# A change to a kernel

A Trainium2 kernel in raw Bass. Each change is traced through the code before it is run; then its result is given, and at the end why.

## The inputs

The reference program's inputs, by name, type and shape:

~~~text
x: float32 [6250, 128]
src: int32 [100000]
dst: int32 [100000]
edge_attr_16: float32 [100000, 16]
edge_type_8: int32 [100000]
edge_weight1: float32 [100000, 1]
L0_gnn_W_l: float32 [128, 128]
L0_gnn_b_l: float32 [128]
L0_gnn_W_r: float32 [128, 128]
L1_gnn_weight: float32 [8, 128, 128]
L1_gnn_bias: float32 [128]
L2_gnn_W: float32 [5, 256, 256]
L2_gnn_w_ih: float32 [768, 256]
L2_gnn_w_hh: float32 [768, 256]
L2_gnn_b_ih: float32 [768]
L2_gnn_b_hh: float32 [768]
L2_gnn_l0_w: float32 [256, 384]
L2_gnn_l0_b: float32 [256]
L2_gnn_l1_w: float32 [128, 256]
L2_gnn_l1_b: float32 [128]
L3_gnn_eW1: float32 [272, 128]
L3_gnn_eb1: float32 [128]
L3_gnn_eW2: float32 [128, 128]
L3_gnn_eb2: float32 [128]
L3_gnn_nW1: float32 [256, 128]
L3_gnn_nb1: float32 [128]
L3_gnn_nW2: float32 [128, 128]
L3_gnn_nb2: float32 [128]
~~~

## The kernel

This version passes the check below. Parts that the changes do not touch are left out, as marked.

~~~python
from contextlib import ExitStack
import concourse.bass as bass
from concourse import mybir
F32 = mybir.dt.float32
I32 = mybir.dt.int32
ALU = mybir.AluOpType
ACT = mybir.ActivationFunctionType
AX = mybir.AxisListType
D = 128
LANES = 125
TILES = 50
NODES = LANES * TILES
PAIRS = TILES // 2
# ... lines 14 to 17 left out
SLOT = 128
# ... lines 19 to 25 left out
HALF = 4
GROUP = 16
RING = 32
CHUNKS = -(-((EDGES + TILES * (SLOT - 1)) // SLOT) // RING) * RING
TURNS = CHUNKS // RING
# ... lines 31 to 36 left out
CREDIT = 8
# ... lines 38 to 46 left out
STATE = 2 * D
GATES = 3 * STATE
# ... lines 49 to 51 left out
    def __init__(self, eng, sem, start=0):
        self.eng, self.sem, self.done = eng, sem, start
# ... lines 54 to 59 left out
        self.count, self.unroll, self.before, self.after = count, unroll, before, after
# ... lines 61 to 74 left out
    def wait(self, eng, sem, i, off, per=1):
# ... lines 76 to 82 left out
    def sem(name):
        made.append(nc.alloc_semaphore(name))
        return made[-1]
# ... lines 86 to 95 left out
        x2=dram("x2", (NODES, D)),
        rel=dram("rel", (NODES * RELS, D)),
        state=[dram("state0", (NODES, STATE)), dram("state1", (NODES, STATE))],
# ... lines 99 to 103 left out
        sem = semaphores(nc, c)
# ... lines 105 to 126 left out
def sort_edges(nc, K, T, scattered, src, dst, edge_attr, edge_type, edge_weight):
    with ExitStack() as c:
        def sb(name, shape, dt=F32):
            return c.enter_context(nc.sbuf_tensor(name, shape, dt))
        sem = semaphores(nc, c)
        L, C = SLOT, COLS
        FIVE = 5
# ... lines 134 to 139 left out
        spare_i, spare, off_tile = sb("spare_i", [L, C], I32), sb("spare", [L, C]), sb("off_tile", [L, C])
        bucket = sb("bucket", [L, C])
        lane = [sb("dst_lane", [L, C]), sb("src_lane", [L, C])]
        row = [sb("dst_row", [L, C]), sb("src_row", [L, C])]
# ... lines 144 to 155 left out
        first, end, last = sb("first", [128, TILES]), sb("end", [128, TILES]), sb("last", [128, TILES])
# ... lines 157 to 166 left out
        cleared, keys_in, rest_in, attr_in = sem("cleared"), sem("keys_in"), sem("rest_in"), sem("attr_in")
# ... lines 168 to 175 left out
        passed, issued = sem("passed"), sem("issued")
# ... lines 177 to 413 left out
    return bass.RuntimeValue.of_register_unchecked(eng.to_reg(value)).with_bounds(min_val=low, max_val=high)
class Turn:
    def __init__(self, eng, rnd, i, rounds=1):
        self.eng, self.i = eng, i
        self.first = i if isinstance(i, int) else None
        total = rounds * (TURNS + 2)
        turn, two, pair = rnd * TURNS + i, rnd * TILES + 2 * i, rnd * PAIRS + i
        if not isinstance(turn, int):
            turn, two, pair = (held(eng, v, 0, k * total) for v, k in ((turn, 1), (two, 2), (pair, 1)))
        self.turn, self.two, self.pair = turn, two, pair
    def chunks(self, more=0):
        return self.first is None or self.first * RING + more < CHUNKS
    def has(self, b, back=0):
        return self.first is None or 0 <= 2 * self.first + b - LAG - back < TILES
    def place(self, b, back=0):
        return self.two + (b - LAG - back)
    def place_in_round(self, b, back=0):
        return 2 * self.i + (b - LAG - back)
    def half(self, h):
        return self.turn * (2 * GROUP // HALF) + h
    def chunk(self, r):
        return self.turn * RING + r
    def column(self, r, n):
        return bass.ds(self.i * RING + r, n)
def turns(eng, rnd, body, rounds=1):
# ... lines 439 to 449 left out
PE, DVE, ACTE, SPE = (mybir.EngineType.PE, mybir.EngineType.DVE, mybir.EngineType.Activation, mybir.EngineType.SP)
def columns_of_places(nc, eng, kind, K, turn, b, table="slot_col1", high=(TILES - 1) * SLOT):
    now, back = turn.has(b), turn.has(b, 1)
# ... lines 453 to 462 left out
        def sem(n):
            return make(f"{name}_{n}")
# ... lines 465 to 468 left out
        self.added = sem("added")
# ... lines 470 to 492 left out
class Late:
    def __init__(self, K, T, loaded, done):
        self.K, self.T, self.loaded, self.done = K, T, loaded, done
        self.read, self.at = 0, 0
    def load(self, sp, n):
        if self.read > 0:
            sp.wait_ge(self.done, 16 * self.read)
        sp.dma_start(self.K["late_rec"][:, 0:n, :].rearrange("p c w -> p (c w)"),
                     self.T["late"][:, self.read * REC2:(self.read + n) * REC2]).then_inc(self.loaded, 16)
        self.read += n
    def scatter(self, pool, n, nth):
        pool.wait_ge(self.loaded, 16 * nth)
        for c in range(n):
            pool.indirect_dma_start(
                out=self.T["slots2"],
# ... lines 508 to 514 stand in the diff
    else:
        pe.wait_ge(scaled, turn.half(h + 1))
    pe.wait_ge(S.added, turn.chunk((h - 1) * HALF) + CREDIT)
    for k in range(HALF):
# ... lines 519 to 530 stand in the diff
                      K["rec"][:, cols, 1:2].to_broadcast([128, HALF, LANES]), ALU.is_equal).then_inc(S.onehot, 1)
def build_first(dve, K, S):
    for q in range(AHEAD):
        build_onehots(dve, K, S, q, slice(q * HALF, (q + 1) * HALF))
def add_half(nc, dve, K, S, prod, turn, h, added_to):
    cols = numbers_of(nc, dve, DVE, K["chunk_col1"], turn.i * RING + h * HALF, HALF, (TILES - 1) * SLOT)
    dve.wait_ge(S.summed, turn.half(h + 1) + CREDIT)
    for k in range(HALF):
        dve.wait_ge(S.added, turn.chunk(h * HALF + k) + CREDIT)
        into, of = added_to(cols[k], prod[h % 2 * 2 + k // 2][:, k % 2 * STATE:k % 2 * STATE + STATE])
# ... lines 541 to 544 left out
    def sb(n, shape, dt=F32):
        return c.enter_context(nc.sbuf_tensor(f"{name}_{n}", shape, dt))
    make = semaphores(nc, c)
    def sem(n):
        return make(f"{name}_{n}")
    def bank(n):
        return c.enter_context(nc.psum_tensor(f"{name}_{n}", [128, 512], F32))
# ... lines 552 to 560 left out
        self.passed = sem("moment_passed")
    def moments(self, dve, y, n):
        step = Steps(dve, self.moment_step, n)
# ... lines 564 to 571 left out
        step = Steps(dve, self.scale_step, n)
# ... lines 573 to 575 left out
def layer0(nc, K, T, late, x, w_l, b_l, w_r, rel_weight):
    c, sb, sem, bank = phase(nc, "l0")
    with c:
# ... lines 579 to 581 left out
        xs, x1 = sb("xs", [LANES, D]), sb("x1", [LANES, D])
# ... lines 583 to 587 left out
        prod = [bank(f"prod{q}") for q in range(4)]
        trs, out_ps, rel_ps = bank("trs"), bank("out_ps"), [bank(f"rel_ps{q}") for q in range(2)]
        both_ps, x1t_ps = trs[:, 0:2 * SLOT].rearrange("p (k n) -> p k n", k=2), trs[:, 2 * SLOT:3 * SLOT]
        S = GatherSems(sem, "g")
        loaded, ones_set, zeroed = sem("loaded"), sem("ones_set"), sem("zeroed")
        mean_step, mean_ok, sum_step, square_ok, length_ok = (
            sem(n) for n in ("mean_step", "mean_ok", "sum_step", "square_ok", "length_ok"))
        cleared, xs_ok, o_ok, x1_kept = sem("cleared"), sem("xs_ok"), sem("o_ok"), sem("x1_kept")
        both_ps_ok, both_ok, out_ok, length_step, y_ok, x1_ok = (
            sem(n) for n in ("both_ps_ok", "both_ok", "out_ok", "length_step", "y_ok", "x1_ok"))
        x1t_ps_ok, x1t_ok, rel_ps_ok, rel_ok, stored = (
            sem(n) for n in ("x1t_ps_ok", "x1t_ok", "rel_ps_ok", "rel_ok", "stored"))
        block = c.enter_context(nc.Block())
        agg, state = K["agg"], K["state"]
        ahalves = halves_of(agg)
        FIRST = D // 2 + 1
        def sums(col, n=FIRST):
# ... lines 605 to 635 left out
        def _(pe):
            pe.sem_inc(S.summed, CREDIT)
            pe.wait_ge(ones_set, 2)
            def body(turn):
                for b in range(2):
                    now, back = columns_of_places(nc, pe, PE, K, turn, b)
                    for n in range(4):
# ... lines 643 to 661 left out
                        if n == 2 and now is not None:
                            pe.wait_ge(both_ok, turn.place(b) + 1)
                            pe.matmul(out_ps[0:LANES, 0:D], both_t[:, 0, 0:LANES], wl[:], start=True, stop=False)
                            pe.matmul(out_ps[0:LANES, 0:D], both_t[:, 1, 0:LANES], wr[:], start=False, stop=False)
# ... lines 666 to 672 stand in the diff
            def body(turn):
                for b in range(2):
                    now, back = columns_of_places(nc, act, ACTE, K, turn, b)
# ... lines 676 to 748 left out
class GatedWeights:
    def __init__(self, sb, sem, bank, K, w_ih, w_hh, b_ih, b_hh, l0_w, l1_w):
        self.K, self.biases = K, (b_ih, b_hh)
        self.plan = (("w_ih", w_ih, K["w_ih_t"]), ("w_hh", w_hh, K["w_hh_t"]), ("l0_w", l0_w, K["l0_t"]),
                     ("l1_w", l1_w, K["l1_t"]))
        self.raw, self.jobs = [], []
        for name, w, t in self.plan:
# ... lines 756 to 758 left out
            else:
                raw = sb(name, [128, rows, w.shape[1]])[:]
            self.raw.append(raw)
            for k in range(cols):
                for q in range(0, rows, 4):
# ... lines 764 to 778 stand in the diff
            if n >= 2:
                pe.wait_ge(self.tr_used, n - 1)
            for j, block in enumerate(blocks):
                last = pe.transpose(self.tr[n % 2][:, j * 128:(j + 1) * 128], block, self.K["ident"][:])
            last.then_inc(self.tr_ok, 1)
    def keep(self, act):
        for n, (blocks, dst) in enumerate(self.jobs):
            act.wait_ge(self.tr_ok, n + 1)
# ... lines 787 to 795 stand in the diff
        bias_all = sb("bias_all", [LANES, D])
        y, x2 = sb("y", [LANES, D]), sb("x2", [LANES, 2, D])
# ... lines 798 to 809 stand in the diff
            return agg[0:LANES, bass.ds(col, D)]
        @block.sync
        def _(sp):
            sp.dma_start(bias_all[:], bias.rearrange("(a f) -> a f", a=1).to_broadcast([LANES, D]))\
                .then_inc(loaded, 16)
# ... lines 815 to 841 left out
        def _(pe):
            pe.sem_inc(S.summed, CREDIT)
# ... lines 844 to 857 stand in the diff
        def _(act):
# ... lines 859 to 865 left out
            def body(turn):
                for b in range(2):
                    now, _ = columns_of_places(nc, act, ACTE, K, turn, b)
                    for n in range(4):
# ... lines 870 to 872 left out
                        if n == 1 and now is not None:
                            norm.deviation(act, K, turn.place(b))
# ... lines 875 to 882 stand in the diff
        @block.vector
        def _(dve):
            def body(turn):
                for b in range(2):
                    now, _ = columns_of_places(nc, dve, DVE, K, turn, b)
                    for n in range(4):
# ... lines 889 to 898 left out
                        if n == 1 and now is not None:
# ... lines 900 to 902 left out
                            norm.scaled(dve, x2[:, odd, :], y[:], turn.place(b)).then_inc(x2_ok, 1)
            dve.memset(zero_rows[:], 0.0).then_inc(zeros_made, 1)
            dve.sem_inc(S.added, CREDIT)
            build_first(dve, K, S)
            dve.wait_ge(loaded, 16)
            turns(dve, 0, body)
            gated.add_biases(dve)
# ... lines 910 to 951 stand in the diff
                sp.dma_start(b0[:], l0_b.rearrange("(q p) -> p q", p=128)).then_inc(loaded, 16)
            sp.dma_start(b1[:], l1_b.rearrange("(a f) -> a f", a=1).to_broadcast([LANES, D])).then_inc(loaded, 16)
            for k in range(2):
                sp.dma_start(w_edge[:, k, :], e_w1[k * D:(k + 1) * D, :]).then_inc(loaded, 16)
            sp.dma_start(b_edge[:], e_b1.rearrange("(a f) -> a f", a=1)).then_inc(loaded, 16)
            x2_rows, col_rows = (T[n].rearrange("(p t) f -> p t f", p=LANES) for n in ("x2", "xcol"))
            def weight(rnd):
                if rnd > 0:
                    sp.wait_ge(wt_ok, rnd)
                sp.dma_start(raw[:], w[rnd].rearrange("(s p) m -> p s m", p=128)).then_inc(raw_in, 16)
            weight(0)
            for rnd in range(LAST):
                into = T["state"][(rnd + 1) % 2].rearrange("(p t) w -> p t w", p=LANES)
                def body(turn):
                    for b in range(2):
# ... lines 967 to 973 stand in the diff
                late.load(sp, LATE_ROUND)
                turns(sp, rnd, body, rounds)
            def last_body(turn):
                for b in range(2):
                    odd = (b + 1) % 2
                    if turn.has(b, -1):
# ... lines 980 to 983 left out
                        sp.dma_start(xs[:, even, :], x2_rows[:, bass.ds(tile, 1), :].rearrange("p t f -> p (t f)"))\
                            .then_inc(xs_in[even], 16)
                    if turn.has(b, 1):
                        even = 1 - odd
                        tile = numbers_of(nc, sp, SPE, K["slot_tile1"], turn.place_in_round(b, 1), 1, TILES - 1)[0]
                        sp.wait_ge(proj_ok, turn.place_in_round(b, 1) + 1)
# ... lines 990 to 995 stand in the diff
        @block.gpsimd
        def _(pool):
            for rnd in range(rounds):
                table = T["state"][rnd % 2]
                if rnd > 0:
                    for q in range(2):
                        pool.wait_ge(stored[q], rnd * STORED + 16)
                gather_rows(pool, K, S, table, STATE, rnd)
# ... lines 1004 to 1016 stand in the diff
                    for m in range(2):
                        last = pe.transpose(rest[:, (m * 2 + s) * 128:(m * 2 + s + 1) * 128],
                                            raw[:, s, m * 128:(m + 1) * 128], K["ident"][:])
                last.then_inc(tr_ok, 1)
                pe.wait_ge(wt_ok, rnd + 1)
                for s in range(2):
                    for h in range(2):
                        for m in range(2):
                            last = pe.matmul(combined[2 * s + h][:, 0:GATES // 2], wt[:, m, s * 128:(s + 1) * 128],
                                             K["w_ih_t"][:, m, h * GATES // 2:(h + 1) * GATES // 2],
                                             start=(m == 0), stop=(m == 1))
# ... lines 1028 to 1043 stand in the diff
                    for b in range(2):
# ... lines 1045 to 1059 stand in the diff
                round_of(rnd)
            combine(LAST)
            def last_body(turn):
                for b in range(2):
                    now, back = columns_of_places(nc, pe, PE, K, turn, b)
# ... lines 1065 to 1083 stand in the diff
                            pe.matmul(proj_ps[0:LANES, 0, :], v, w_edge[:, 0, :], start=True, stop=False)
                            pe.matmul(proj_ps[0:LANES, 0, :], K["ones"][0:1, 0:LANES], b_edge[:],
# ... lines 1086 to 1116 stand in the diff
                        last = act.copy(w_comb[:, s, h * GATES // 2:(h + 1) * GATES // 2],
                                        combined[2 * s + h][:, 0:GATES // 2])
                last.then_inc(comb_ok, 1)
# ... lines 1120 to 1140 stand in the diff
                        now, _ = columns_of_places(nc, act, ACTE, K, turn, b)
                        odd = (b + 1) % 2
                        for n in range(4):
                            stage_next(act, K, S, 0, turn, 4 * b + n)
# ... lines 1145 to 1154 stand in the diff
            def last_body(turn):
                for b in range(2):
                    now, back = columns_of_places(nc, act, ACTE, K, turn, b)
                    odd = (b + 1) % 2
# ... lines 1159 to 1216 stand in the diff
                    for n in range(4):
                        if turn.chunks():
                            add_half(nc, dve, K, S, prod, turn, 4 * b + n, into)
                        if now is not None:
                            gate(turn, n, b, now)
            dve.sem_inc(S.added, CREDIT)
# ... lines 1223 to 1225 left out
            with dve.Fori(0, LAST) as rnd:
                turns(dve, rnd, body, rounds)
                dve.wait_ge(cleared, rnd * TILES + TILES)
            def last_body(turn):
                for b in range(2):
                    now, _ = columns_of_places(nc, dve, DVE, K, turn, b)
                    odd = (b + 1) % 2
# ... lines 1233 to 1250 stand in the diff
    with c:
        HALVES = CHUNKS // HALF
        W = HALF * D
# ... lines 1254 to 1263 left out
        pre1, hid, hid_t = sb("pre1", [128, W]), sb("hid", [128, 2, W]), sb("hid_t", [D, 2, HALF * SLOT])
# ... lines 1265 to 1269 left out
        onehot_ps, slots_ps, hid_ps, hid_t_ps, msg_ps, sum_ps = (
            bank(n) for n in ("onehot_ps", "slots_ps", "hid_ps", "hid_t_ps", "msg_ps", "sum_ps"))
        loaded, zeroed = sem("loaded"), sem("zeroed")
        slots_in = [sem(f"slots_in{q}") for q in range(DEEP)]
        idx_ok, issued, onehot_ok = sem("idx_ok"), sem("issued"), sem("onehot_ok")
        tr_ps_ok, tr_ok = sem("tr_ps_ok"), sem("tr_ok")
        hid_ps_ok, pre1_ok, hid_ok = sem("hid_ps_ok"), sem("pre1_ok"), sem("hid_ok")
        hid_t_ps_ok, hid_t_ok = sem("hid_t_ps_ok"), sem("hid_t_ok")
        msg_ps_ok, pre2_ok, msg_ok = sem("msg_ps_ok"), sem("pre2_ok"), sem("msg_ok")
        sum_ok, added = sem("sum_ok"), sem("added")
        hidn_ps_ok, hidn_ok, yn_ps_ok, y_step = sem("hidn_ps_ok"), sem("hidn_ok"), sem("yn_ps_ok"), sem("y_step")
        x4_ok, stored = sem("x4_ok"), [sem("stored0"), sem("stored1")]
# ... lines 1282 to 1284 left out
        sums = K["state"]
        line = Pipeline(HALVES, DEEP, LEAD, 4 * NODE_LAG - 1)
        number, exists, wait_half, run = line.number, line.exists, line.wait, line.run
        def place(i, off, n, back=0):
            k = off // 4 - NODE_LAG - back
            if off % 4 != n or (i is None and not 0 <= k < TILES):
                return None
            return k if i is None else i * (DEEP // 4) + k
# ... lines 1293 to 1424 left out
            def step(i, off):
                if exists(i, off + 3):
                    q = (off + 3) % FETCH
                    wait_slots(act, i, off + 3)
                    wait_half(act, pre1_ok, i, off - 1)
                    act.copy(idx[:, q * HALF:(q + 1) * HALF], slots[:, (off + 3) % DEEP, :, 0]).then_inc(idx_ok, 1)
                if exists(i, off + 1):
                    b = (off + 1) % 2
                    wait_half(act, tr_ps_ok, i, off + 1)
                    wait_half(act, hid_ps_ok, i, off - 1)
                    act.copy(onehot_t[:, b, :], onehot_ps[0:LANES, :])
                    act.copy(slots_t[:, b, :], slots_ps[0:HALF * REC2, 0:SLOT]).then_inc(tr_ok, 1)
                if exists(i, off - 1):
                    wait_half(act, hid_t_ps_ok, i, off - 1)
                    wait_half(act, msg_ps_ok, i, off - 3)
                    act.copy(hid_t[:, (off - 1) % 2, :], hid_t_ps[:]).then_inc(hid_t_ok, 1)
                if exists(i, off):
                    wait_half(act, pre1_ok, i, off)
                    wait_half(act, hid_t_ps_ok, i, off - 2)
                    act.activation(hid[:, off % 2, :], pre1[:], ACT.Silu).then_inc(hid_ok, 1)
                if exists(i, off - 2):
                    wait_half(act, pre2_ok, i, off - 2)
                    wait_half(act, sum_ok, i, off - 4)
                    act.activation(msg[:, off % 2, :], pre2[:], ACT.Silu).then_inc(msg_ok, 1)
                k = place(i, off, 0, 1)
                if k is not None:
                    norm.deviation(act, K, k)
                k = place(i, off, 1)
                if k is not None:
                    act.wait_ge(hidn_ps_ok, k + 1)
                    if i is not None or k > 0:
                        act.wait_ge(yn_ps_ok, k)
                    act.activation(hidn[:, 0:LANES], hidn_ps[:, 0:LANES], ACT.Silu, bias=b1n[:]).then_inc(hidn_ok, 1)
# ... lines 1458 to 1512 left out
def gnn(nc, x, src, dst, edge_attr_16, edge_type_8, edge_weight1, L0_gnn_W_l, L0_gnn_b_l, L0_gnn_W_r,
# ... lines 1514 to 1516 left out
    with ExitStack() as c:
        K = {}
# ... lines 1519 to 1535 left out
        with ExitStack() as g:
            def scoped(*specs):
                for name, shape, *dt in specs:
                    K[name] = g.enter_context(nc.sbuf_tensor(name, shape, *(dt or [F32])))
# ... lines 1540 to 1546 stand in the diff
        edge_mlp(nc, K, T, late, sems("edge_row_in", FETCH), L3_gnn_eW1, L3_gnn_eW2, L3_gnn_eb2,
# ... lines 1548 to 1571 left out
~~~

## The check

Each version is built for the chip and then run in the instruction-level simulator with its race detector on. The run must end, and the outputs must be finite and agree with the reference within bounds. A version can fail by a data race, a semaphore race, a deadlock, NaN or inf, wrong values, a read of memory that it has not written, or a refusal by the build. The simulator fills memory that was never written with NaN and refuses most reads of bytes that still belong to an earlier tile.

## Change 1, to the kernel above

~~~diff
--- before.py
+++ after.py
@@ -508,7 +508,7 @@
                 out_offset=bass.IndirectOffsetOnAxis(ap=self.K["late_row"][:, self.at + c:self.at + c + 1], axis=0),
                 in_=self.K["late_rec"][:, c, :], in_offset=None).then_inc(self.done, 16)
         self.at += n
-def sum_half(pe, K, S, prod, turn, h, width, by_row, scaled=None):
+def sum_half(pe, K, S, prod, turn, h, width, scaled=None):
     pe.wait_ge(S.onehot, turn.half(h + 1))
     if scaled is None:
         pe.wait_ge(S.row_in[h], turn.turn * (16 * HALF) + 16 * HALF)
@@ -519,12 +519,7 @@
         r = h * HALF + k
         p = prod[h % 2 * 2 + k // 2][:, k % 2 * STATE:k % 2 * STATE + STATE]
         oh = K["onehot"][:, h % ONEHOTS, k, :]
-        if by_row:
-            last = pe.matmul(p[0:LANES, 0:width], oh, K["rows"][:, r, 0:width], start=True, stop=True)
-        else:
-            for s in range(2):
-                last = pe.matmul(p[:, s * SLOT:s * SLOT + LANES], K["rows"][:, r, s * D:(s + 1) * D], oh,
-                                 start=True, stop=True)
+        last = pe.matmul(p[0:LANES, 0:width], oh, K["rows"][:, r, 0:width], start=True, stop=True)
     last.then_inc(S.summed, 1)
 def build_onehots(dve, K, S, q, cols):
     dve.tensor_tensor(K["onehot"][:, q], K["iota_row"][:, None, 0:LANES].to_broadcast([128, HALF, LANES]),
@@ -666,7 +661,7 @@
                             pe.matmul(out_ps[0:LANES, 0:D], K["ones"][0:1, 0:LANES], bl[:], start=False, stop=True)\
                                 .then_inc(out_ok, 1)
                         if turn.chunks():
-                            sum_half(pe, K, S, prod, turn, 4 * b + n, D + 2, True)
+                            sum_half(pe, K, S, prod, turn, 4 * b + n, D + 2)
             turns(pe, 0, body)
         @block.scalar
         def _(act):
@@ -764,15 +759,15 @@
                     n = min(4, rows - q)
                     self.jobs.append(([raw[:, q + j, k * 128:(k + 1) * 128] for j in range(n)],
                                       t[:, k, q * 128:(q + n) * 128]))
-        self.b_raw = [sb("b_ih", [128, 6]), sb("b_hh", [128, 6])]
+        spare = K["rows"][0:1, :, D:STATE]
+        self.b_raw = [spare[:, k * (GATES // D):(k + 1) * (GATES // D), :] for k in range(2)]
         self.tr = [bank("tr0"), bank("tr1")]
         self.loaded, self.tr_ok, self.tr_used = sem("w_loaded"), sem("w_tr_ok"), sem("w_tr_used")
     def load(self, nc, sp):
         for (name, w, t), r in zip(self.plan, self.raw):
             sp.dma_start(r, w.rearrange("(q p) k -> p q k", p=128)).then_inc(self.loaded, 16)
-        with nc.allow_non_contiguous_dma(reason="a few biases by partition"):
-            for b, r in zip(self.biases, self.b_raw):
-                sp.dma_start(r[:], b.rearrange("(q p) -> p q", p=128)).then_inc(self.loaded, 16)
+        for b, r in zip(self.biases, self.b_raw):
+            sp.dma_start(r, b.rearrange("(a q f) -> a q f", a=1, f=D)).then_inc(self.loaded, 16)
     def transpose(self, pe):
         pe.wait_ge(self.loaded, 16 * 6)
         for n, (blocks, _) in enumerate(self.jobs):
@@ -787,9 +782,11 @@
             act.copy(dst, self.tr[n % 2][:, 0:len(blocks) * 128]).then_inc(self.tr_used, 1)
     def add_biases(self, dve):
         dve.wait_ge(self.loaded, 16 * 6)
-        dve.tensor_tensor(self.K["b_rz"][:], self.b_raw[0][:, 0:4], self.b_raw[1][:, 0:4], ALU.add)
-        dve.tensor_copy(self.K["b_n"][:, 0, :], self.b_raw[0][:, 4:6])
-        dve.tensor_copy(self.K["b_n"][:, 1, :], self.b_raw[1][:, 4:6])
+        rz, n = 2 * STATE // D, GATES // D
+        row = self.K["b_row"][:].rearrange("a (q f) -> a q f", f=D)
+        dve.tensor_tensor(row[:, 0:rz, :], self.b_raw[0][:, 0:rz, :], self.b_raw[1][:, 0:rz, :], ALU.add)
+        dve.tensor_copy(row[:, rz:n, :], self.b_raw[0][:, rz:n, :])
+        dve.tensor_copy(row[:, n:n + STATE // D, :], self.b_raw[1][:, rz:n, :])
 def layer1(nc, K, T, late, bias, w_ih, w_hh, b_ih, b_hh, l0_w, l1_w):
     c, sb, sem, bank = phase(nc, "l1")
     with c:
@@ -798,12 +795,11 @@
         zero_rows = sb("zero_rows", [LANES, TILES // 5, D])
         norm = Norm(sb, sem)
         prod = [bank(f"prod{q}") for q in range(4)]
-        tr = bank("tr")
         S = GatherSems(sem, "g")
         gated = GatedWeights(sb, sem, bank, K, w_ih, w_hh, b_ih, b_hh, l0_w, l1_w)
         loaded, zeros_made, zeroed, scaled = sem("loaded"), sem("zeros_made"), sem("zeroed"), sem("scaled")
         sum_step, y_ok, cleared = sem("sum_step"), sem("y_ok"), sem("cleared")
-        x2_ok, tr_ok, kept, stored = sem("x2_ok"), sem("tr_ok"), sem("kept"), [sem("stored0"), sem("stored1")]
+        x2_ok, kept, stored = sem("x2_ok"), sem("kept"), [sem("stored0"), sem("stored1")]
         block = c.enter_context(nc.Block())
         agg, state = K["agg"], K["state"]
         def sums(col):
@@ -844,14 +840,8 @@
             def body(turn):
                 for b in range(2):
                     for n in range(4):
-                        if n == 2 and turn.has(b):
-                            pe.wait_ge(x2_ok, turn.place(b) + 1)
-                            if turn.has(b, 1):
-                                pe.wait_ge(kept, turn.place(b))
-                            pe.transpose(tr[:, 0:LANES], x2[:, (b + 1) % 2, :], K["ident"][0:LANES, 0:LANES])\
-                                .then_inc(tr_ok, 1)
                         if turn.chunks():
-                            sum_half(pe, K, S, prod, turn, 4 * b + n, D, True, scaled=scaled)
+                            sum_half(pe, K, S, prod, turn, 4 * b + n, D, scaled=scaled)
             gated.transpose(pe)
             turns(pe, 0, body)
         @block.scalar
@@ -875,8 +865,8 @@
                             act.copy(sums(now), K["zeros"][0:LANES, 0:D])
                             act.copy(state[:, bass.ds(now + WIDE, SLOT)], K["zeros"][:, 0:SLOT]).then_inc(cleared, 1)
                         if n == 2 and now is not None:
-                            act.wait_ge(tr_ok, turn.place(b) + 1)
-                            act.copy(state[:, bass.ds(now, LANES)], tr[:, 0:LANES]).then_inc(kept, 1)
+                            act.wait_ge(x2_ok, turn.place(b) + 1)
+                            act.copy(state[0:LANES, bass.ds(now, D)], x2[:, (b + 1) % 2, :]).then_inc(kept, 1)
             stage_first(act, K, S, 2, 0)
             gated.keep(act)
             turns(act, 0, body)
@@ -910,42 +900,48 @@
 def layer2(nc, K, T, late, w, l0_b, l1_b, e_w1, e_b1, rounds):
     c, sb, sem, bank = phase(nc, "l2")
     with c:
-        raw, wt = sb("w_raw", [128, 2, STATE]), sb("w_t", [128, 2, STATE])
-        gr, gz, u, ng, dd, new = (sb(n, [128, 2, SLOT]) for n in ("gr", "gz", "u", "ng", "dd", "new"))
+        raw, vt = sb("w_raw", [128, 2, STATE]), sb("vt", [128, 4, SLOT])
+        wt = vt[:].rearrange("p (m s) n -> p m (s n)", m=2)
+        gates_rz, u, dd = (sb(n, [LANES, w_]) for n, w_ in (("rz", 2 * STATE), ("u", STATE), ("dd", STATE)))
+        ng, v_rows = u, gates_rz
         row = sb("row", [LANES, 2, STATE])
         b0, b1 = sb("b0", [128, 2]), sb("b1", [LANES, D])
         w_edge, b_edge = sb("w_edge", [D, 2, D]), sb("b_edge", [1, D])
-        xs, xt, hid = sb("xs", [LANES, 2, D]), sb("xt", [D, SLOT]), sb("hid", [D, 2, SLOT])
+        last_t, hid = sb("last_t", [D, 3, SLOT]), sb("hid", [D, 2, SLOT])
         y, x3, x3t = sb("y", [LANES, D]), sb("x3", [LANES, 2, D]), sb("x3t", [D, SLOT])
-        colrow = sb("colrow", [LANES, 2, D])
+        xs, colrow = (raw[0:LANES, k, :].rearrange("p (q f) -> p q f", q=2) for k in range(2))
         norm = Norm(sb, sem)
         prod = [bank(f"prod{q}") for q in range(4)]
-        rh, nz, trs, rest = bank("rh"), bank("nz"), bank("trs"), bank("rest")
+        rz_ps, nn_ps, trs, rest = bank("rz_ps"), bank("nn_ps"), bank("trs"), bank("rest")
         S = GatherSems(sem, "g")
         raw_in, tr_ok, wt_ok, prod_ok, comb_ok = (
             sem(n) for n in ("w_raw_in", "w_tr_ok", "w_t_ok", "w_prod_ok", "w_comb_ok"))
-        rh_ps, nz_ps = sem("rh_ps"), sem("nz_ps")
-        r_ok, z_ok, u_step, u_ok, n_ok = sem("r_ok"), sem("z_ok"), sem("u_step"), sem("u_ok"), sem("n_ok")
+        passed = sem("added_passed")
+        v_ok, vt_ps_ok, vt_ok, rz_ps_ok, nn_ps_ok = sem("v_ok"), sem("vt_ps_ok"), sem("vt_ok"), sem("rz_ps_ok"), sem("nn_ps_ok")
+        rz_ok, u_step, u_ok, n_ok = sem("rz_ok"), sem("u_step"), sem("u_ok"), sem("n_ok")
         new_step, new_ok, kept, cleared = sem("new_step"), sem("new_ok"), sem("kept"), sem("cleared")
-        rows_ps_ok, row_ok, stored = sem("rows_ps_ok"), sem("row_ok"), [sem("stored0"), sem("stored1")]
+        stored = [sem("stored0"), sem("stored1")]
         loaded, xs_in = sem("loaded"), [sem("xs_in0"), sem("xs_in1")]
-        xt_ps_ok, xt_ok, hid_ps_ok, hid_ok, y_ps_ok, y_step = (
-            sem(n) for n in ("xt_ps_ok", "xt_ok", "hid_ps_ok", "hid_ok", "y_ps_ok", "y_step"))
+        last_ps_ok, last_ok, hid_ps_ok, hid_ok, y_ps_ok, y_step = (
+            sem(n) for n in ("last_ps_ok", "last_ok", "hid_ps_ok", "hid_ok", "y_ps_ok", "y_step"))
         x3_ok, x3t_ps_ok, x3t_ok, proj_ps_ok, proj_ok = (
             sem(n) for n in ("x3_ok", "x3t_ps_ok", "x3t_ok", "proj_ps_ok", "proj_ok"))
         x3_kept, col_out = sem("x3_kept"), [sem("col_out0"), sem("col_out1")]
         block = c.enter_context(nc.Block())
         state, agg = halves_of(K["state"]), halves_of(K["agg"])
-        w_comb, w_hh = K["w_comb"], K["w_hh_t"]
-        r_b, h_b, n_b, z_b = (b[:, k * STATE:(k + 1) * STATE].rearrange("p (s n) -> p s n", s=2)
-                              for b, k in ((rh, 0), (rh, 1), (nz, 0), (nz, 1)))
-        xt_ps, x3t_ps, y_ps = (trs[:, k * SLOT:(k + 1) * SLOT] for k in range(3))
+        w_comb, w_hh, b_row = K["w_comb"], K["w_hh_t"], K["b_row"]
+        RZ = 2 * STATE
+        vt_ps = trs[:].rearrange("p (k n) -> p k n", k=4)
+        x3t_ps = rest[:, 0:SLOT]
         hid_ps, proj_ps = (rest[:, k * STATE:(k + 1) * STATE].rearrange("p (s n) -> p s n", s=2) for k in range(2))
-        combined = [rh, nz, trs, rest]
+        y_ps = rest[:, STATE:STATE + D]
+        combined = [rz_ps, nn_ps, trs, rest]
         LAST = rounds - 1
         STORED = 16 * PAIRS
-        def nodes(col):
-            return bass.ds(col, LANES)
+        def tile_rows(area, col):
+            return area[0:LANES, :, bass.ds(col, D)]
+        def halved(a):
+            return a.rearrange("p (s n) -> p s n", s=2)
         @block.sync
         def _(sp):
             with nc.allow_non_contiguous_dma(reason="a few biases by partition"):
@@ -967,7 +963,7 @@
                         if turn.has(b):
                             odd = (b + 1) % 2
                             tile = numbers_of(nc, sp, SPE, K["slot_tile1"], turn.place_in_round(b), 1, TILES - 1)[0]
-                            sp.wait_ge(row_ok, turn.place(b) + 1)
+                            sp.wait_ge(new_ok, turn.place(b) + 1)
                             sp.dma_start(into[:, bass.ds(tile, 1), :].rearrange("p t w -> p (t w)"), row[:, odd, :])\
                                 .then_inc(stored[odd], 16)
                 weight(rnd + 1)
@@ -990,6 +986,7 @@
                         sp.dma_start(col_rows[:, bass.ds(tile, 1), :].rearrange("p t f -> p (t f)"),
                                      colrow[:, even, :]).then_inc(col_out[even], 16)
             late.load(sp, LATE_LAST)
+            sp.wait_ge(wt_ok, rounds)
             turns(sp, LAST, last_body, rounds)
             for q in range(2):
                 sp.wait_ge(col_out[q], STORED)
@@ -1004,13 +1001,10 @@
                 late.scatter(pool, LATE_ROUND if rnd < LAST else LATE_LAST, 3 + rnd)
         @block.tensor
         def _(pe):
-            def product(b, gate, pairs):
-                for s in range(2):
-                    out = slice(gate * STATE + s * D, gate * STATE + (s + 1) * D)
-                    for n, (weight, of) in enumerate(pairs):
-                        last = pe.matmul(b[:, s, 0:LANES], weight[:, n % 2, out], of[n % 2],
-                                         start=(n == 0), stop=(n == len(pairs) - 1))
-                return last
+            def product(out, at, width, pairs, bias):
+                for n, (v, weight) in enumerate(pairs):
+                    pe.matmul(out, vt[:, v, 0:LANES], weight[:, v % 2, at:at + width], start=(n == 0), stop=False)
+                return pe.matmul(out, K["ones"][0:1, 0:LANES], b_row[:, bias:bias + width], start=False, stop=True)
             def combine(rnd):
                 pe.wait_ge(raw_in, rnd * 16 + 16)
                 for s in range(2):
@@ -1028,16 +1022,20 @@
                 last.then_inc(prod_ok, 1)
             def gates(turn, n, b, col, rnd):
                 place = turn.place(b)
-                sums, old = [agg[:, k, nodes(col)] for k in range(2)], [state[:, k, nodes(col)] for k in range(2)]
                 if n == 0:
                     if turn.first is not None and turn.place_in_round(b) == 0:
                         pe.wait_ge(comb_ok, rnd + 1)
-                    pe.wait_ge(S.added, turn.chunk(b * GROUP) + CREDIT)
-                    product(r_b, 0, [(w_comb, sums), (w_comb, sums), (w_hh, old), (w_hh, old)])
-                    product(h_b, 2, [(w_hh, old), (w_hh, old)]).then_inc(rh_ps, 1)
+                    pe.wait_ge(v_ok, place + 1)
+                    for k in range(4):
+                        last = pe.transpose(vt_ps[:, k, 0:LANES], v_rows[:, k * D:(k + 1) * D],
+                                            K["ident"][0:LANES, 0:LANES])
+                    last.then_inc(vt_ps_ok, 1)
                 if n == 1:
-                    product(n_b, 2, [(w_comb, sums), (w_comb, sums)])
-                    product(z_b, 1, [(w_comb, sums), (w_comb, sums), (w_hh, old), (w_hh, old)]).then_inc(nz_ps, 1)
+                    pe.wait_ge(vt_ok, place + 1)
+                    product(rz_ps[0:LANES, 0:RZ], 0, RZ, [(0, w_comb), (1, w_comb), (2, w_hh), (3, w_hh)], 0)\
+                        .then_inc(rz_ps_ok, 1)
+                    product(nn_ps[0:LANES, STATE:RZ], RZ, STATE, [(2, w_hh), (3, w_hh)], GATES)
+                    product(nn_ps[0:LANES, 0:STATE], RZ, STATE, [(0, w_comb), (1, w_comb)], RZ).then_inc(nn_ps_ok, 1)
             def round_of(rnd):
                 combine(rnd)
                 def body(turn):
@@ -1045,15 +1043,9 @@
                         now, _ = columns_of_places(nc, pe, PE, K, turn, b)
                         for n in range(4):
                             if turn.chunks():
-                                sum_half(pe, K, S, prod, turn, 4 * b + n, STATE, False)
+                                sum_half(pe, K, S, prod, turn, 4 * b + n, STATE)
                             if now is not None:
                                 gates(turn, n, b, now, rnd)
-                            if n == 3 and now is not None:
-                                pe.wait_ge(new_ok, turn.place(b) + 1)
-                                for s in range(2):
-                                    last = pe.transpose(trs[0:LANES, s * D:(s + 1) * D], new[:, s, 0:LANES],
-                                                        K["ident"][:])
-                                last.then_inc(rows_ps_ok, 1)
                 turns(pe, rnd, body, rounds)
             pe.sem_inc(S.summed, CREDIT)
             with pe.Fori(0, LAST) as rnd:
@@ -1065,19 +1057,36 @@
                     odd = (b + 1) % 2
                     for n in range(4):
                         if turn.chunks():
-                            sum_half(pe, K, S, prod, turn, 4 * b + n, STATE, False)
+                            sum_half(pe, K, S, prod, turn, 4 * b + n, STATE)
                         if n == 0 and back is not None:
+                            pe.wait_ge(last_ok, turn.place_in_round(b, 1) + 1)
+                            if turn.has(b, 2):
+                                pe.wait_ge(proj_ok, turn.place_in_round(b, 1))
+                            for s in range(2):
+                                for k in range(3):
+                                    last = pe.matmul(hid_ps[:, s, 0:LANES], K["l0_t"][:, k, s * 128:(s + 1) * 128],
+                                                     last_t[:, k, 0:LANES], start=(k == 0), stop=(k == 2))
+                            last.then_inc(hid_ps_ok, 1)
+                        if n == 1 and back is not None:
                             pe.wait_ge(hid_ok, turn.place_in_round(b, 1) + 1)
                             for k in range(2):
                                 last = pe.matmul(y_ps[0:LANES, :], hid[:, k, 0:LANES], K["l1_t"][:, k, :],
                                                  start=(k == 0), stop=(k == 1))
                             last.then_inc(y_ps_ok, 1)
-                        if n == 2 and back is not None:
+                        if now is not None:
+                            gates(turn, n, b, now, LAST)
+                        if n == 3 and back is not None:
                             pe.wait_ge(x3_ok, turn.place_in_round(b, 1) + 1)
-                            if now is not None:
-                                pe.wait_ge(xt_ok, turn.place_in_round(b) + 1)
                             pe.transpose(x3t_ps[:, 0:LANES], x3[:, 1 - odd, :], K["ident"][0:LANES, 0:LANES])\
                                 .then_inc(x3t_ps_ok, 1)
+                        if n == 3 and now is not None:
+                            if turn.first == 1:
+                                pe.wait_ge(loaded, 16 * 5)
+                            pe.wait_ge(xs_in[odd], (turn.i + (b - 2)) * 16 + 16)
+                            pe.wait_ge(new_ok, turn.place(b) + 1)
+                            for k, v in enumerate((row[:, odd, 0:D], row[:, odd, D:STATE], xs[:, odd, :])):
+                                last = pe.transpose(vt_ps[:, k, 0:LANES], v, K["ident"][0:LANES, 0:LANES])
+                            last.then_inc(last_ps_ok, 1)
                         if n == 3 and back is not None:
                             pe.wait_ge(x3t_ok, turn.place_in_round(b, 1) + 1)
                             v = x3t[:, 0:LANES]
@@ -1086,31 +1095,12 @@
                                       start=False, stop=True)
                             pe.matmul(proj_ps[0:LANES, 1, :], v, w_edge[:, 1, :], start=True, stop=True)\
                                 .then_inc(proj_ps_ok, 1)
-                        if now is not None:
-                            gates(turn, n, b, now, LAST)
-                        if n == 1 and now is not None:
-                            if turn.first == 1:
-                                pe.wait_ge(loaded, 16 * 5)
-                            if turn.has(b, 1):
-                                pe.wait_ge(y_step, turn.place_in_round(b, 1) * 2 + 1)
-                            pe.wait_ge(xs_in[odd], (turn.i + (b - 2)) * 16 + 16)
-                            pe.transpose(xt_ps[:, 0:LANES], xs[:, odd, :], K["ident"][0:LANES, 0:LANES])\
-                                .then_inc(xt_ps_ok, 1)
-                        if n == 3 and now is not None:
-                            pe.wait_ge(xt_ok, turn.place_in_round(b) + 1)
-                            pe.wait_ge(new_ok, turn.place(b) + 1)
-                            for s in range(2):
-                                for k in range(3):
-                                    v = xt[:, 0:LANES] if k == 2 else new[:, k, 0:LANES]
-                                    last = pe.matmul(hid_ps[:, s, 0:LANES], K["l0_t"][:, k, s * 128:(s + 1) * 128], v,
-                                                     start=(k == 0), stop=(k == 2))
-                            last.then_inc(hid_ps_ok, 1)
             turns(pe, LAST, last_body, rounds)
         @block.scalar
         def _(act):
             def combine(rnd):
                 act.wait_ge(tr_ok, rnd + 1)
-                act.copy(wt[:].rearrange("p m s -> p (m s)"), rest[:]).then_inc(wt_ok, 1)
+                act.copy(vt[:].rearrange("p k n -> p (k n)"), rest[:]).then_inc(wt_ok, 1)
                 act.wait_ge(prod_ok, rnd + 1)
                 for s in range(2):
                     for h in range(2):
@@ -1120,21 +1110,18 @@
             def gate(turn, n, b, col):
                 place = turn.place(b)
                 if n == 0:
-                    act.wait_ge(rh_ps, place + 1)
-                    act.activation(gr[:, 0, 0:LANES], r_b[:, 0, 0:LANES], ACT.Sigmoid, bias=K["b_rz"][:, 0:1])
-                    act.activation(gr[:, 1, 0:LANES], r_b[:, 1, 0:LANES], ACT.Sigmoid, bias=K["b_rz"][:, 1:2])\
-                        .then_inc(r_ok, 1)
+                    act.copy(halved(v_rows[:, STATE:2 * STATE]), tile_rows(state, col))
+                    act.wait_ge(S.added, turn.chunk(b * GROUP) + CREDIT)
+                    act.sem_inc(passed, 1)
+                    act.copy(halved(v_rows[:, 0:STATE]), tile_rows(agg, col)).then_inc(v_ok, 1)
+                    act.wait_ge(vt_ps_ok, place + 1)
+                    act.copy(vt[:, :, 0:LANES], vt_ps[:, :, 0:LANES]).then_inc(vt_ok, 1)
                 if n == 1:
-                    act.wait_ge(nz_ps, place + 1)
-                    act.activation(gz[:, 0, 0:LANES], z_b[:, 0, 0:LANES], ACT.Sigmoid, bias=K["b_rz"][:, 2:3])
-                    act.activation(gz[:, 1, 0:LANES], z_b[:, 1, 0:LANES], ACT.Sigmoid, bias=K["b_rz"][:, 3:4])\
-                        .then_inc(z_ok, 1)
-                    act.copy(agg[:, :, bass.ds(col, SLOT)], K["zeros"][:].rearrange("p (s n) -> p s n", s=2))\
-                        .then_inc(cleared, 1)
+                    act.wait_ge(rz_ps_ok, place + 1)
+                    act.activation(gates_rz[:], rz_ps[0:LANES, 0:RZ], ACT.Sigmoid).then_inc(rz_ok, 1)
+                    act.copy(tile_rows(agg, col), halved(K["zeros"][0:LANES, :])).then_inc(cleared, 1)
                     act.wait_ge(u_ok, place + 1)
-                    act.activation(ng[:, 0, 0:LANES], u[:, 0, 0:LANES], ACT.Tanh, bias=K["b_n"][:, 0, 0:1])
-                    act.activation(ng[:, 1, 0:LANES], u[:, 1, 0:LANES], ACT.Tanh, bias=K["b_n"][:, 0, 1:2])\
-                        .then_inc(n_ok, 1)
+                    act.activation(ng[:], u[:], ACT.Tanh).then_inc(n_ok, 1)
             with act.Fori(0, LAST) as rnd:
                 def body(turn):
                     for b in range(2):
@@ -1145,10 +1132,9 @@
                             if now is not None:
                                 gate(turn, n, b, now)
                             if n == 3 and now is not None:
-                                act.wait_ge(rows_ps_ok, turn.place(b) + 1)
-                                act.wait_ge(stored[odd], (turn.pair + (b - 2)) * 16 + 16)
-                                act.copy(row[:, odd, :], trs[0:LANES, 0:STATE]).then_inc(row_ok, 1)
-                                act.copy(state[:, :, nodes(now)], new[:, :, 0:LANES]).then_inc(kept, 1)
+                                act.wait_ge(new_ok, turn.place(b) + 1)
+                                act.sem_inc(passed, 1)
+                                act.copy(tile_rows(state, now), halved(row[:, odd, :])).then_inc(kept, 1)
                 stage_first(act, K, S, 0, rnd)
                 combine(rnd)
                 turns(act, rnd, body, rounds)
@@ -1159,58 +1145,53 @@
                     for n in range(4):
                         stage_next(act, K, S, 0, turn, 4 * b + n)
                         if n == 0 and back is not None:
+                            act.wait_ge(hid_ps_ok, turn.place_in_round(b, 1) + 1)
+                            for s in range(2):
+                                last = act.activation(hid[:, s, 0:LANES], hid_ps[:, s, 0:LANES], ACT.Relu,
+                                                      bias=b0[:, s:s + 1])
+                            last.then_inc(hid_ok, 1)
+                        if now is not None:
+                            gate(turn, n, b, now)
+                        if n == 2 and back is not None:
                             norm.deviation(act, K, turn.place_in_round(b, 1))
-                        if n == 2 and back is not None:
+                        if n == 3 and back is not None:
                             act.wait_ge(x3t_ps_ok, turn.place_in_round(b, 1) + 1)
                             act.copy(x3t[:, 0:LANES], x3t_ps[:, 0:LANES])
                             act.copy(K["state"][:, bass.ds(back + WIDE, LANES)], x3t_ps[:, 0:LANES]).then_inc(x3t_ok, 1)
                             act.copy(K["agg"][0:LANES, bass.ds(back + WIDE, D)], x3[:, 1 - odd, :]).then_inc(x3_kept, 1)
-                        if n == 1 and now is not None:
-                            act.wait_ge(xt_ps_ok, turn.place_in_round(b) + 1)
-                            act.copy(xt[:, 0:LANES], xt_ps[:, 0:LANES]).then_inc(xt_ok, 1)
-                        if now is not None:
-                            gate(turn, n, b, now)
                         if n == 3 and now is not None:
-                            act.wait_ge(hid_ps_ok, turn.place_in_round(b) + 1)
+                            act.wait_ge(last_ps_ok, turn.place_in_round(b) + 1)
+                            act.copy(last_t[:, :, 0:LANES], vt_ps[:, 0:3, 0:LANES]).then_inc(last_ok, 1)
                         if n == 3 and back is not None:
                             act.wait_ge(proj_ps_ok, turn.place_in_round(b, 1) + 1)
                             act.copy(K["agg"][0:LANES, bass.ds(back, D)], proj_ps[0:LANES, 0, :])
                             if turn.has(b, 3):
                                 act.wait_ge(col_out[1 - odd], (turn.i - 2) * 16)
                             act.copy(colrow[:, 1 - odd, :], proj_ps[0:LANES, 1, :]).then_inc(proj_ok, 1)
-                        if n == 3 and now is not None:
-                            for s in range(2):
-                                last = act.activation(hid[:, s, 0:LANES], hid_ps[:, s, 0:LANES], ACT.Relu,
-                                                      bias=b0[:, s:s + 1])
-                            last.then_inc(hid_ok, 1)
             stage_first(act, K, S, 0, LAST)
             combine(LAST)
             turns(act, LAST, last_body, rounds)
         @block.vector
         def _(dve):
             def into(col, p):
-                return agg[:, :, nodes(col)], p.rearrange("p (s n) -> p s n", s=2)[:, :, 0:LANES]
-            def gate(turn, n, b, col):
+                return tile_rows(agg, col), halved(p[0:LANES, :])
+            def gate(turn, n, b, col, last=False):
                 place = turn.place(b)
-                if n == 0:
-                    dve.wait_ge(r_ok, place + 1)
-                    dve.scalar_tensor_tensor(u[:, 0, 0:LANES], h_b[:, 0, 0:LANES], K["b_n"][:, 1, 0:1],
-                                             gr[:, 0, 0:LANES], ALU.add, ALU.mult)
-                    dve.scalar_tensor_tensor(u[:, 1, 0:LANES], h_b[:, 1, 0:LANES], K["b_n"][:, 1, 1:2],
-                                             gr[:, 1, 0:LANES], ALU.add, ALU.mult).then_inc(u_step, 1)
+                odd = (b + 1) % 2
                 if n == 1:
-                    dve.wait_ge(z_ok, place + 1)
+                    dve.wait_ge(rz_ok, place + 1)
+                    dve.wait_ge(nn_ps_ok, place + 1)
+                    dve.tensor_tensor(u[:], nn_ps[0:LANES, STATE:RZ], gates_rz[:, 0:STATE], ALU.mult)\
+                        .then_inc(u_step, 1)
                     dve.wait_ge(u_step, place + 1)
-                    dve.tensor_tensor(u[:, :, 0:LANES], u[:, :, 0:LANES], n_b[:, :, 0:LANES], ALU.add)\
-                        .then_inc(u_ok, 1)
+                    dve.tensor_tensor(u[:], u[:], nn_ps[0:LANES, 0:STATE], ALU.add).then_inc(u_ok, 1)
                 if n == 2:
-                    old = state[:, :, nodes(col)]
                     step = Steps(dve, new_step, place * 2)
                     dve.wait_ge(n_ok, place + 1)
-                    step(dve.tensor_tensor(dd[:, :, 0:LANES], old, ng[:, :, 0:LANES], ALU.subtract))
-                    step(dve.tensor_tensor(dd[:, :, 0:LANES], dd[:, :, 0:LANES], gz[:, :, 0:LANES], ALU.mult))
-                    dve.tensor_tensor(new[:, :, 0:LANES], dd[:, :, 0:LANES], ng[:, :, 0:LANES], ALU.add)\
-                        .then_inc(new_ok, 1)
+                    step(dve.tensor_tensor(halved(dd[:]), tile_rows(state, col), halved(ng[:]), ALU.subtract))
+                    step(dve.tensor_tensor(dd[:], dd[:], gates_rz[:, STATE:RZ], ALU.mult))
+                    dve.wait_ge(stored[odd], LAST * STORED + 16 if last else (turn.pair + (b - 2)) * 16 + 16)
+                    dve.tensor_tensor(row[:, odd, :], dd[:], ng[:], ALU.add).then_inc(new_ok, 1)
             def body(turn):
                 for b in range(2):
                     now, _ = columns_of_places(nc, dve, DVE, K, turn, b)
@@ -1233,18 +1214,18 @@
                     for n in range(4):
                         if turn.chunks():
                             add_half(nc, dve, K, S, prod, turn, 4 * b + n, into)
-                        if n == 0 and turn.has(b, 1):
+                        if n == 1 and turn.has(b, 1):
                             step = Steps(dve, y_step, turn.place_in_round(b, 1) * 2)
                             dve.wait_ge(y_ps_ok, turn.place_in_round(b, 1) + 1)
                             step(dve.tensor_tensor(y[:], y_ps[0:LANES, :], b1[:], ALU.add))
                             step(dve.scalar_tensor_tensor(y[:], y[:], 0.0, xs[:, 1 - odd, :], ALU.max, ALU.add))
                             norm.moments(dve, y[:], turn.place_in_round(b, 1))
-                        if n == 1 and turn.has(b, 1):
+                        if now is not None:
+                            gate(turn, n, b, now, True)
+                        if n == 2 and turn.has(b, 1):
                             if turn.has(b, 3):
                                 dve.wait_ge(x3_kept, turn.place_in_round(b, 2))
                             norm.scaled(dve, x3[:, 1 - odd, :], y[:], turn.place_in_round(b, 1)).then_inc(x3_ok, 1)
-                        if now is not None:
-                            gate(turn, n, b, now)
             turns(dve, LAST, last_body, rounds)
 def edge_mlp(nc, K, T, late, row_in, e_w1, e_w2, e_b2, n_w1, n_b1, n_w2, n_b2, out):
     c, sb, sem, bank = phase(nc, "l3")
@@ -1540,7 +1521,7 @@
             scoped(("onehot", [128, ONEHOTS, HALF, LANES]), ("rows", [128, RING, STATE]), ("idx", [128, RING], I32))
             layer0(nc, K, T, late, x, L0_gnn_W_l, L0_gnn_b_l, L0_gnn_W_r, L1_gnn_weight)
             scoped(("w_ih_t", [128, 2, GATES]), ("w_hh_t", [128, 2, GATES]), ("w_comb", [128, 2, GATES]),
-                   ("l0_t", [128, 3, 256]), ("l1_t", [128, 2, D]), ("b_rz", [128, 4]), ("b_n", [128, 2, 2]))
+                   ("l0_t", [128, 3, 256]), ("l1_t", [128, 2, D]), ("b_row", [1, GATES + STATE]))
             layer1(nc, K, T, late, L1_gnn_bias, L2_gnn_w_ih, L2_gnn_w_hh, L2_gnn_b_ih, L2_gnn_b_hh, L2_gnn_l0_w,
                    L2_gnn_l1_w)
             layer2(nc, K, T, late, L2_gnn_W, L2_gnn_l0_b, L2_gnn_l1_b, L3_gnn_eW1, L3_gnn_eb1, L2_gnn_W.shape[0])
~~~

### Trace

1. Hunks in order.
- `sum_half` loses `by_row`. Every `prod` region becomes `[0:125, 0:width]`. Layer 0's call is adapted.
- `GatedWeights`: `b_raw` moves into `K["rows"][0:1, :, D:STATE]`. `add_biases` fills `b_row` `[1, 1024]`.
- Layer 1: bank `tr` and `tr_ok` go. ScalarE copies `x2` by rows into `state`.
- Layer 2 setup: `wt` is a view of `vt`, `ng` of `u`, `v_rows` of `gates_rz`, and `xs`/`colrow` of `raw`. Banks are `rz_ps, nn_ps, trs, rest`, with nine new semaphores for eight removed.
- SP: store waits `new_ok`; `wt_ok >= rounds` is added before the last round.
- PE: row-form gates, four transposes, bias by a K=1 matmul, last round reordered.
- ScalarE and VectorE: gates by rows. The `stored` wait moves to VectorE.
- `scoped`: `b_row` replaces `b_rz`, `b_n`.

2. Biases. GATES=768, so `b_raw[0]` is ring slots 0..5 and `b_raw[1]` slots 6..11, columns 128..255 of partition 0. Six DMAs (four weights, two biases) make 96, matching `16 * 6`. Can a gather overwrite them? Layer 1 sums width `D`, and `rel` is D wide; the gather body is left out, but printed use touches columns 0..127 only. Layer 0's D+2 reads and layer 2's full rows belong to other blocks. `row[:, 0:4]` is the r,z sum, `4:6` is b_ih n, `6:8` is b_hh n. The products use offsets 0, 512 (`RZ`) and 768 (`GATES`), which agree.

3. Layer 1 state. Does anyone overwrite `x2` before ScalarE reads it? The copy waits `x2_ok >= place+1` and increments `kept`. The VectorE lines 900-902 are left out. The removed PE wait on `kept` protected only bank `tr`, now gone. VectorE raises `x2_ok` at n=1 and ScalarE waits at n=2, so there is no cycle. State is `[125 nodes, 128 features]` at column `now`, and `tile_rows` reads the same form.

4. Space. PSUM: layer 1 has 4+2 banks, layer 2 has 4+4=8, exactly full at 2 KiB each. SBUF: `b_row` costs 4096 bytes on every partition. Layer 2's own buffers shrink: gates 6 KiB to 4, `xs` and `colrow` 1 KiB each to 0, `xt` 0.5 KiB to `last_t` 1.5. Net there is about +1 KiB; layer 1 grows about 4 KiB. The total cannot be formed from printed lines.

5. `wt` on `vt`. ScalarE writes 512 columns in order m*2+s, which the view `m (s n)` reproduces. Next round's overwrite waits `tr_ok`, which PE raises after all earlier products. Per the Trainium skill's tensor-engine page, matmuls complete in program order, so those reads of `vt` are finished. The first gate's `vt` write waits `vt_ps_ok`, behind the combine matmuls. PE also overwrites `rz_ps`, `nn_ps`, `trs` in combine: it waits `wt_ok`, which ScalarE gives only after its final n=3 `new_ok`, hence after VectorE's last `nn_ps` read. Closed.

6. `xs`/`colrow` on `raw`. The final weight load is read by PE transposes, then `tr_ok`, ScalarE copy, `wt_ok = rounds`. SP waits exactly that before `last_body`, so the first `xs` DMA cannot hit unread weights.

7. One gate, place p. ScalarE copies state into `v_rows[:, 256:512]`, waits `S.added` with the same value PE used before, copies agg to `0:256`, gives `v_ok`. Is `gates_rz` still being read for p-1? VectorE's z multiply precedes `new_ok(p-1)`. ScalarE waits that in `body`; in `last_body` it waits `last_ps_ok`, which PE gives after `new_ok`. PE transposes into `trs` (4 x 128 columns, one bank), gives `vt_ps_ok`; ScalarE copies, gives `vt_ok`. Sigmoid overwrites `v_rows` only after `rz_ps_ok`, behind the transposes on PE.

8. PSUM in the gates. `rz_ps` is 125 x 512 fp32, a full bank: four K=128 matmuls and the bias in one group. In `nn_ps` the group at 256:512 ends before the group at 0:256 starts; the second `start` clears bits, not data, and nothing later adds to the first. VectorE waits `nn_ps_ok`, from the last. Both VectorE instructions take one PSUM and one SBUF input. The next writes follow `vt_ok(p+1)`, after `new_ok(p)`. No collision found.

9. State read by ScalarE next round after its own write: is it ordered? ScalarE is strict FIFO, though issue order alone would not prove data visibility. A later copy signals `v_ok`; PE waits it and returns `vt_ps_ok`, which ScalarE waits long before revisiting the tile. That round trip orders them. `passed` has no printed waiter and constrains nothing.

10. `ng = u`: VectorE adds, gives `u_ok`; Tanh in place gives `n_ok`; VectorE rereads after it. The next `u` write, on VectorE, comes after its wait on `rz_ok(p+1)`, which ScalarE gives only after `new_ok(p)`. Math: ng + z*(old-ng), as before.

11. `row`. For pair index j, `(pair + b - 2)*16 + 16` counts the earlier stores of that parity plus a 16 credit; its increment is not printed, but removed ScalarE code used the same value. The last round waits the total, `LAST*STORED+16`. Reuse against PE's `row` reads of p-2 is ordered through `rz_ps_ok`, `rz_ok`. Against ScalarE's state copy of p-2, `n_ok` orders it.

12. `rest` in the last round: `hid_ps` 0:256, `x3t_ps` 0:128, `y_ps` 256:384, `proj_ps` 256:512. For back tile q: hid waits `last_ok` and `proj_ok >= q` (q=0 has no predecessor); y waits `hid_ok`; x3t waits `x3_ok`, after VectorE's y read; proj waits `x3t_ok`, raised by the second ScalarE read. All are serial, so overlap and same-bank access close. For place 0, combine's `rest` read is covered by `comb_ok`.

13. Deadlock, middle trip. n=0: PE hid, ScalarE relu, ScalarE `v_ok`, PE transposes. n=1: PE y then products; VectorE y and moments then u; ScalarE Tanh. n=2: VectorE `new_ok` then scaled, ScalarE deviation. n=3: PE x3t, last transposes, ScalarE x3t copy then `last_t`, PE proj, ScalarE proj. Each order matches its partner. At the end only `back` runs: `last_ok(49)` was already given. At place 0 the `loaded` wait (five DMAs, 80) precedes use of `b0`, `b1`, `w_edge` through `last_ps_ok`.

14. `xs` reload at place-1's parity: lines 980-983 are left out. PE's new read precedes hid, y and VectorE's y-step read, so a wait on the latter covers it.

15. Weighing. No printed line yields a fault. The riskiest new access is `xs` on `raw`, closed by `sp.wait_ge(wt_ok, rounds)`; next is shared bank `rest`, closed by `proj_ok` and `x3_ok`. What remains is layer 1 space and unseen lines. The forecast is a pass.

Verdict before the run: it passes the check (chance of passing: 77 in 100).

### Result

The version passed the check. It also gave the right result on a Trainium2 chip.

## Why change 1 passed

A near version failed with a data race:

~~~text
PsumBankConflict: PSUM bank conflict (core 0): Activation READ(l2_rest) and the earlier PE WRITE(l2_rest) both use PSUM bank 7, partitions 0-31, and nothing orders them: the earlier instruction is PE instruction #8626 and engine Activation is only synchronized with PE instructions through #8616.
Prior Instruction I-11990 :  PE Matmult out=[dt.float32@l2_rest_set+128:[[512, 128], [1, 125]]] in=[dt.float32@l2_last_t_set+256:[[384, 128], [1, 125]], dt.float32@l0_t_set+640:[[768, 128], [1, 128]]] start_tensor_calc=False stop_tensor_calc=True tile_size=(128, 128) tile_position=(0, 0)  update:S[l2_hid_ps_ok]++1
[cut]
~~~

From that version to this one:

~~~diff
--- before.py
+++ after.py
@@ -1061,4 +1061,6 @@
                         if n == 0 and back is not None:
                             pe.wait_ge(last_ok, turn.place_in_round(b, 1) + 1)
+                            if turn.has(b, 2):
+                                pe.wait_ge(proj_ok, turn.place_in_round(b, 1))
                             for s in range(2):
                                 for k in range(3):
@@ -1174,5 +1176,5 @@
             def into(col, p):
                 return tile_rows(agg, col), halved(p[0:LANES, :])
-            def gate(turn, n, b, col):
+            def gate(turn, n, b, col, last=False):
                 place = turn.place(b)
                 odd = (b + 1) % 2
@@ -1189,5 +1191,5 @@
                     step(dve.tensor_tensor(halved(dd[:]), tile_rows(state, col), halved(ng[:]), ALU.subtract))
                     step(dve.tensor_tensor(dd[:], dd[:], gates_rz[:, STATE:RZ], ALU.mult))
-                    dve.wait_ge(stored[odd], (turn.pair + (b - 2)) * 16 + 16)
+                    dve.wait_ge(stored[odd], LAST * STORED + 16 if last else (turn.pair + (b - 2)) * 16 + 16)
                     dve.tensor_tensor(row[:, odd, :], dd[:], ng[:], ALU.add).then_inc(new_ok, 1)
             def body(turn):
@@ -1220,5 +1222,5 @@
                             norm.moments(dve, y[:], turn.place_in_round(b, 1))
                         if now is not None:
-                            gate(turn, n, b, now)
+                            gate(turn, n, b, now, True)
                         if n == 2 and turn.has(b, 1):
                             if turn.has(b, 3):
~~~

The tightest place is the single bank `rest`, which holds `hid_ps`, `x3t_ps`, `y_ps` and `proj_ps`. In the last round ScalarE raises `last_ok` for tile q at n=3, before it waits `proj_ps_ok` and reads `proj_ps` of tile q-1. So `pe.wait_ge(last_ok, ...)` alone lets PE start tile q's hid matmuls, at n=0 of the next half turn, while ScalarE still reads q-1's projections from the same bank.

`pe.wait_ge(proj_ok, turn.place_in_round(b, 1))` closes this. The value is q, reached only after ScalarE's second `proj_ps` copy for q-1.

The near version lacked that wait. It also differs in the last round's `stored` wait, whose count there grew with `turn.pair` although no printed line of `last_body` stores a `row`; that is a separate matter of whether the wait can end, and the message does not report it. The message names the PE matmul I-11990 into `l2_rest` at +128, with `update:S[l2_hid_ps_ok]++1`: the last hid matmul. The Activation READ is not identified; it is likely a `proj_ps` copy. The counts fit: after PE #8616, likely the projection matmul behind `proj_ps_ok`, four `sum_half` matmuls and six hid matmuls end at #8626.

The rule comes from the message and from the Trainium skill's PSUM page: two engines may not use one bank and quadrant unordered, even at disjoint columns. That page gives a hardware error and wrong reads for such a collision. The near version on a chip: not run.

The trace in hindsight. The forecast was right. Step 12 decided it: it laid out the column ranges of `rest`, treated same-bank access as the hazard, and named `proj_ok >= q` for the hid matmuls, the wait whose absence made the near version fail. It did not spell out that `last_ok` comes before the projection read. Step 4 rested on a space total that cannot be formed from printed lines, and the accepted build settles it. Steps 2, 3, 11 and 14 leaned on left-out lines: the gather body, lines 900-902, the `stored` credit and the wait before the `xs` load. The passing run found no fault in them, and the chip gave the right result.

To carry over. When several results are packed into one PSUM bank and the engine order is rearranged, check for each new matmul into the bank that the other engine's last read of every region there, not only of the overwritten columns, comes before a semaphore the matmul waits on.
